# A change to a kernel

A Trainium2 kernel in raw Bass. Each change is traced through the code before it is run; then its result is given, and at the end why.

## The inputs

The reference program's inputs, by name, type and shape:

~~~text
x: float32 [64, 128, 128]
ctx_1024: float32 [64, 77, 128]
mask_Bx1xSxS2_ik1: int32 [64, 1, 128, 77]
L0_xattn_w_out: float32 [128, 128]
L0_xattn_b_out: float32 [128]
L0_ffn_router_w: float32 [16, 128]
L0_ffn_correction_bias: float32 [16]
L0_ffn_gate_w: float32 [16, 128, 32]
L0_ffn_up_w: float32 [16, 128, 32]
L0_ffn_down_w: float32 [16, 32, 128]
L0_ffn_shared_gate_w: float32 [256, 128]
L0_ffn_shared_up_w: float32 [256, 128]
L0_ffn_shared_down_w: float32 [128, 256]
L1_xattn_ln_m_g: float32 [128]
L1_xattn_ln_m_b: float32 [128]
L1_xattn_ln_l_g: float32 [128]
L1_xattn_ln_l_b: float32 [128]
L1_xattn_Wq: float32 [128, 1024]
L1_xattn_Wkv: float32 [128, 2048]
L1_xattn_Wout: float32 [1024, 128]
L1_ffn_w_gate: float32 [384, 128]
L1_ffn_w_up: float32 [384, 128]
L1_ffn_w_down: float32 [128, 384]
~~~

## The kernel

This version passes the check below. Parts that the changes do not touch are left out, as marked.

~~~python
from contextlib import ExitStack
import numpy as np
import concourse.bass as bass
from concourse import mybir
F32 = mybir.dt.float32
F32R = mybir.dt.float32r
BF16 = mybir.dt.bfloat16
I32 = mybir.dt.int32
I16 = mybir.dt.int16
U16 = mybir.dt.uint16
ALU = mybir.AluOpType
ACT = mybir.ActivationFunctionType
AX = mybir.AxisListType
RMAX = bass.bass_isa.ReduceOp.max
P = 128
# ... lines 16 to 60 left out
        at = 4 * self.group + self.k + lag
# ... lines 62 to 92 left out
        self.nc.clear_and_free_semaphores(self.sems)
        self.nc.all_engine_barrier()
    def sb(self, name, shape, dt):
        return self.stack.enter_context(self.nc.sbuf_tensor(name, shape, dt))
    def sem(self, name):
        if self.sems is not None:
            self.sems.append(self.nc.alloc_semaphore(name=name))
            return self.sems[-1]
        return self.stack.enter_context(self.nc.semaphore(name))
def later_weights(T, dram, raw):
    return [(T["tri"], dram["tri"]), (T["expert_rows"], dram["expert_rows"]), (T["blockstart"], dram["blockstart"][:, 0:256]),
            (T["router"], dram["router"]), (T["router_bias"], dram["router_bias"].partition_broadcast(P)),
            (raw["gu"], dram["gate_up"].rearrange("c (s j h) -> c s j h", s=2, j=6)),
            (T["down"], dram["down"].rearrange("(j h) c -> h j c", h=P)),
            (raw["wq"], dram["wq"].rearrange("(j d) c -> d j c", d=P)), (raw["wk"], dram["wk"].rearrange("(j d) c -> d j c", d=P)),
            (raw["wv"], dram["wv"]), (T["w_out1"], dram["w_out1"].rearrange("(j d) c -> d j c", d=P)), (T["ln_cols"], dram["ln_cols"])]
def prepare_weights(nc, T, bank, raw, loaded, count):
    with ExitStack() as stack:
        core = Core(nc, stack)
        wv_hi = core.sem("wv_hi_done")
        gu_hi = core.sem("gate_up_hi_done")
        qk_turned = core.sem("query_and_key_weights_turned")
        wk_hi = core.sem("key_weights_hi_done")
        block = stack.enter_context(nc.Block())
        @block.scalar
        def _(act):
            act.wait_ge(loaded, 16 * count)
            nc.scalar.copy(T["gate_up"][0][:, :, :, :], raw["gu"][:, :, :, :]).then_inc(gu_hi, 1)
            nc.scalar.copy(T["wv"][0][:, :], raw["wv"][:, :]).then_inc(wv_hi, 1)
            for k in range(2):
                act.wait_ge(qk_turned, k + 1)
                nc.scalar.copy(T["wk"][0][:, 4 * k:4 * k + 4, :], bank[k][:, :].rearrange("p (j c) -> p j c", j=4)).then_inc(wk_hi, 1)
            for k in range(2):
                act.wait_ge(qk_turned, k + 3)
                nc.scalar.activation(T["wq"][:, 4 * k:4 * k + 4, :], bank[2 + k][:, :].rearrange("p (j c) -> p j c", j=4), ACT.Copy, scale=64 ** -0.5)
        @block.tensor
        def _(pe):
            pe.wait_ge(loaded, 16 * count)
            for k in range(4):
                w = raw[("wk", "wq")[k // 2]]
                for i in range(4):
                    mm = pe.transpose(bank[k][:, i * P:(i + 1) * P], w[:, 4 * (k % 2) + i, :], T["ident"][:, :])
                mm.then_inc(qk_turned, 1)
        @block.vector
        def _(dve):
            dve.wait_ge(loaded, 16 * count)
            dve.wait_ge(gu_hi, 1)
            nc.vector.tensor_tensor(T["gate_up"][1][:, :, :, :], raw["gu"][:, :, :, :], T["gate_up"][0][:, :, :, :].bitcast(F32), ALU.subtract)
            dve.wait_ge(wv_hi, 1)
            nc.vector.tensor_tensor(T["wv"][1][:, :], raw["wv"][:, :], T["wv"][0][:, :].bitcast(F32), ALU.subtract)
            for k in range(2):
                dve.wait_ge(wk_hi, k + 1)
                nc.vector.tensor_tensor(T["wk"][1][:, 4 * k:4 * k + 4, :], bank[k][:, :].rearrange("p (j c) -> p j c", j=4),
                                        T["wk"][0][:, 4 * k:4 * k + 4, :].bitcast(F32), ALU.subtract)
def load_first(nc, dram, T, bank):
    NB = T["batches"]
    W = T["ffn1"]
    with ExitStack() as stack:
        core = Core(nc, stack)
        raw = [core.sb(f"f1_{n}_raw", [P, 12, 32], F32) for n in ("gate", "up", "down")]
        step = core.sb("f1_weight_step", [P, 3, 12], F32)
        inverse = core.sb("f1_weight_inverse", [P, 3, 12], F32)
        turned = core.sb("f1_weight_turned", [P, 2, 3, P], F32)
        x_in = [core.sem(f"x_in{k}") for k in range(4)]
        w_in = core.sem("f1_weights_in")
# ... lines 158 to 163 stand in the diff
        kept = core.sem("f1_weight_kept")
        hi_ready = core.sem("f1_weight_hi_ready")
        block = stack.enter_context(nc.Block())
        @block.sync
        def _(sp):
            q = NB // 4
            def load_x(k):
                sp.dma_start(T["x"][:, k * q:(k + 1) * q, :],
                             dram["x"][k * q:(k + 1) * q].rearrange("b t c -> t b c")).then_inc(x_in[k], 16)
            load_x(0)
            for k, name in enumerate(("w_gate", "w_up")):
                sp.dma_start(raw[k][:, :, :].rearrange("p (j r) i -> p j (r i)", j=3), dram[name].rearrange("(j p) c -> p j c", p=P)).then_inc(w_in, 16)
            sp.dma_start(raw[2][:, :, :].rearrange("p r i -> p (r i)"), dram["w_down"]).then_inc(w_in, 16)
            load_x(1)
            load_x(2)
            load_x(3)
            sp.dma_start(T["w_out0"][:, :], dram["w_out0"]).then_inc(w_out0_in, 16)
            sp.wait_ge(w_out0_in, 16)
        @block.vector
        def _(dve):
            steps = 0
            def then(instruction):
                nonlocal steps
                instruction.then_inc(chain, 1)
                steps += 1
                dve.wait_ge(chain, steps)
            def statistics(k):
                dve.wait_ge(x_in[k], 16)
                with dve.Fori(k * NB // 16, (k + 1) * NB // 16) as i:
                    for b in range(4):
                        nc.vector.bn_stats(T["x_stats"][:, 4 * i + b, :], T["x"][:, 4 * i + b, :])
            def quantise(k):
                w = raw[k][:, :, :]
                wide = lambda t: t[:, k, :].unsqueeze(2).to_broadcast([P, 12, 32])
                then(nc.vector.tensor_reduce(step[:, k, :], w, AX.X, ALU.max, apply_absolute_value=True))
                then(nc.vector.tensor_scalar(step[:, k, :], step[:, k, :], 1.0 / 7.0, 1e-12, ALU.mult, ALU.max))
                then(nc.vector.reciprocal(inverse[:, k, :], step[:, k, :]))
                then(nc.vector.tensor_tensor(w, w, wide(inverse), ALU.mult))
                then(nc.vector.tensor_scalar(w, w, ROUND, -ROUND, ALU.add, ALU.add))
                then(nc.vector.tensor_scalar(w, w, 7.0, -8.0, ALU.min, ALU.max))
# ... lines 204 to 210 stand in the diff
                quantise(k)
            for k in range(2):
                dve.wait_ge(hi_ready, k + 1)
                nc.vector.tensor_tensor(W["gu"][1][:, k, :, :], turned[:, k, :, :], W["gu"][0][:, k, :, :].bitcast(F32), ALU.subtract)
            for k in range(1, 4):
                statistics(k)
        @block.tensor
        def _(pe):
            for k in range(3):
                pe.wait_ge(chain, 7 * k + 7)
                for j in range(3):
                    mm = pe.transpose(bank[k][:, j * P:(j + 1) * P], raw[k][:, 4 * j:4 * j + 4, :].rearrange("p r i -> p (r i)"), T["ident"][:, :])
# ... lines 223 to 235 stand in the diff
                act.wait_ge(kept, k + 1)
# ... lines 237 to 243 stand in the diff
        n = jobs[0][1].shape[1]
        mean_gap = core.sb(name + "_mean_gap", [P, n], F32)
        var = core.sb(name + "_var", [P, n], F32)
        root = core.sb(name + "_root", [P, n], F32)
        first = core.sb(name + "_first", [P, n], F32)
        step = core.sem(name + "_vector_step")
        var_ready = core.sem(name + "_var_ready")
        rooted = core.sem(name + "_rooted")
        block = stack.enter_context(nc.Block())
        @block.vector
        def _(dve):
            steps, roots = 0, 0
            def then(instruction):
                nonlocal steps
                instruction.then_inc(step, 1)
                steps += 1
                dve.wait_ge(step, steps)
            for stats, mean, rstd, p, twice in jobs:
                gap, v, r, f, m = mean_gap[0:p, :], var[0:p, :], root[0:p, :], first[0:p, :], mean[0:p, :, 0]
                then(nc.vector.tensor_tensor(gap, stats[0:p, :, 1], stats[0:p, :, 4], ALU.subtract))
                then(nc.vector.tensor_tensor(gap, gap, gap, ALU.mult))
                then(nc.vector.tensor_tensor(m, stats[0:p, :, 1], stats[0:p, :, 4], ALU.add))
                then(nc.vector.tensor_scalar(m, m, 0.5, None, ALU.mult))
                then(nc.vector.tensor_tensor(v, stats[0:p, :, 2], stats[0:p, :, 5], ALU.add))
                then(nc.vector.tensor_scalar(gap, gap, 0.25, EPS, ALU.mult, ALU.add))
                then(nc.vector.scalar_tensor_tensor(v, v, 1.0 / P, gap, ALU.mult, ALU.add))
                nc.vector.tensor_scalar(v, v, 0.0, None, ALU.add).then_inc(var_ready, 1)
                roots += 1
                dve.wait_ge(rooted, roots)
                if not twice:
                    then(nc.vector.reciprocal(rstd[0:p, :, 0], r))
                    continue
                then(nc.vector.reciprocal(f, r))
                then(nc.vector.tensor_scalar(v, v, -EPS, None, ALU.add))
                then(nc.vector.tensor_tensor(v, v, f, ALU.mult))
                then(nc.vector.tensor_tensor(v, v, f, ALU.mult))
                nc.vector.tensor_scalar(v, v, EPS, None, ALU.add).then_inc(var_ready, 1)
                roots += 1
                dve.wait_ge(rooted, roots)
                then(nc.vector.reciprocal(r, r))
                then(nc.vector.tensor_tensor(rstd[0:p, :, 0], r, f, ALU.mult))
        @block.scalar
        def _(act):
            roots = 0
            for stats, mean, rstd, p, twice in jobs:
                for _ in range(1 + twice):
                    roots += 1
                    act.wait_ge(var_ready, roots)
                    nc.scalar.activation(root[0:p, :], var[0:p, :], ACT.Sqrt).then_inc(rooted, 1)
def attention0(nc, dram, T, bank, later, loaded):
    NB = T["batches"]
    S = 77
    W = 4 * S
    ROWS = 103
    CHUNKS = (0, ROWS, W - ROWS)
    PIECES = []
    for c, first in enumerate(CHUNKS):
        for i in range(4):
            lo, hi = max(S * i, first + (c == 2)), min(S * i + S, first + ROWS)
            if lo < hi:
                PIECES.append((c, i, lo - first, hi - first, lo - S * i))
    D = 128
    SCALE = float(1.0 / np.sqrt(np.float32(D)))
    with ExitStack() as stack:
        core = Core(nc, stack, clear=True)
# ... lines 309 to 332 left out
        zeroed = core.sem("a0_zeroed")
# ... lines 334 to 360 left out
        TURN, PT, AV, SCORES = bank[0], bank[1:3], bank[3], bank[4:8]
        Y = AV[:, 128:256]
        block = stack.enter_context(nc.Block())
        @block.sync
        def _(sp):
            def load_rows(b, k):
                for c, i, lo, hi, key in PIECES:
                    sp.dma_start(flat[lo:hi, k, c * D:(c + 1) * D], dram["ctx"][b, key:key + hi - lo]).then_inc(flat_in[k], 16)
            def load(b, k, first):
# ... lines 370 to 373 left out
                sp.dma_start(ctx[:, k, :], dram["ctx"][b]).then_inc(ctx_in[k], 16)
                if not first:
                    load_rows(b, k)
            def load_masks(i):
                sp.dma_start(mask[:, :, :], dram["mask"][bass.ds(4 * i, 4)].rearrange("b q s -> q b s")).then_inc(mask_in, 16)
# ... lines 379 to 381 left out
            sp.wait_ge(zeroed, 1)
# ... lines 383 to 397 left out
        def _(pool):
            nc.gpsimd.memset(flat[:, :, :], 0.0).then_inc(zeroed, 1)
            nc.gpsimd.memset(own[:, :, :, :], 0.0).then_inc(zeroed, 1)
            nc.gpsimd.memset(heads[:, :, :], 0.0).then_inc(zeroed, 1)
            pool.wait_ge(zeroed, 3)
            nc.gpsimd.tensor_tensor(heads[:, :, :], heads[:, :, :], T["headmask"][:, :].unsqueeze(2).to_broadcast([P, 4, S]), ALU.add).then_inc(zeroed, 1)
            pool.wait_ge(zeroed, 4)
            def by_head(t, p):
                wait(pool, masked, 4 * (t - 1))
                pool.wait_ge(k_hi_ready, t + 1)
                nc.gpsimd.tensor_tensor(kb_hi[:, p, :].rearrange("p (i s) -> p i s", i=4), k_hi[:, :].bitcast(F32).unsqueeze(1).to_broadcast([P, 4, S]),
                                        heads[:, :, :], ALU.mult).then_inc(kb_ready, 1)
                pool.wait_ge(k_lo_ready, t + 1)
                nc.gpsimd.tensor_tensor(kb_lo[:, p, :].rearrange("p (i s) -> p i s", i=4), k_lo[:, :].bitcast(F32).unsqueeze(1).to_broadcast([P, 4, S]),
                                        heads[:, :, :], ALU.mult).then_inc(kb_ready, 1)
            def values(t, k):
                pool.wait_ge(flat_in[k], 24 * (t - k) + 96)
                wait(pool, av_done, t - 3)
                nc.gpsimd.tensor_tensor(v[:, k, :, :, :].rearrange("s c g (i d) -> s (c g i) d", i=4),
                                        flat[:, k, :].rearrange("s (n d) -> s n d", d=8),
                                        owns[:, :, :, :].rearrange("s c g i -> s (c g i)").unsqueeze(2).to_broadcast([ROWS, 48, 8]), ALU.mult).then_inc(v_ready, 1)
            def scale(n, half, p):
                pool.wait_ge(rden_done, 2 * n + half + 1)
                h = slice(8 * half, 8 * half + 8)
                nc.gpsimd.tensor_tensor(probs[:, p, h, :], probs[:, p, h, :], rden[:, h].unsqueeze(2).to_broadcast([P, 8, S]), ALU.mult).then_inc(scaled, 1)
# ... lines 423 to 436 left out
        def _(dve):
            dve.wait_ge(zeroed, 4)
# ... lines 439 to 445 left out
            def low_keys(t):
# ... lines 447 to 449 left out
                nc.vector.tensor_tensor(k_lo[:, :], TURN[:, P:P + S], k_hi[:, :].bitcast(F32), ALU.subtract).then_inc(k_lo_ready, 1)
            def low_queries(t, p):
                dve.wait_ge(q_hi_ready, t + 1)
                wait(dve, masked, 4 * (t - 1))
                nc.vector.tensor_tensor(q_lo[:, p, :], TURN[:, 0:P], q_hi[:, p, :].bitcast(F32), ALU.subtract).then_inc(q_lo_ready, 1)
# ... lines 455 to 464 left out
            def add(b):
                dve.wait_ge(y_done, b + 1)
                nc.vector.tensor_tensor(T["x"][:, b, :], Y, T["x"][:, b, :], ALU.add).then_inc(x_ready, 1)
# ... lines 468 to 497 left out
            for c, i, lo, hi, _ in PIECES:
                nc.vector.tensor_reduce(own[:, c, :, i:i + 1], T["ident"][0:ROWS, lo:hi].unsqueeze(1), AX.X, ALU.add).then_inc(own_ready, 1)
            dve.wait_ge(own_ready, len(PIECES))
            nc.vector.tensor_copy(owns[:, :, :, :], own[:, :, :, :].to_broadcast([ROWS, 3, 4, 4])).then_inc(owns_ready, 1)
            pipelined_by_four(dve, NB, 3, step)
        @block.scalar
        def _(act):
            nc.scalar.preload_act_table(ACT.Exp)
            act.wait_ge(zeroed, 4)
# ... lines 507 to 512 left out
            def normal_rows(t):
                wait(act, turned, t)
                nc.scalar.activation(xn[:, :], T["x"][:, t, :], ACT.Identity, bias=offset[:, t, :], scale=T["rstd"][:, t, :]).then_inc(xn_ready, 1)
# ... lines 516 to 531 left out
                    keep_probs(last, 0, 1 - k % 2)
                    keep_probs(last, 1, 1 - k % 2)
                if t is not None:
                    high_rows(t, (k + 1) % 2)
                if n is not None:
                    for g in range(4):
                        exponential(n, g, k % 2)
                if ahead is not None:
                    normal_rows(ahead)
                if last is not None:
                    keep_probs(last, 2, 1 - k % 2)
                    keep_probs(last, 3, 1 - k % 2)
                if late is not None:
                    keep_outputs(late)
            act.wait_ge(offset_ready, 1)
            normal_rows(0)
            high_rows(0, 0)
            normal_rows(1)
            pipelined_by_four(act, NB, 3, step)
        @block.tensor
        def _(pe):
            pe.wait_ge(zeroed, 4)
            def turn_rows(t, k):
                pe.wait_ge(xn_ready, t + 1)
                pe.wait_ge(ctx_in[k], 4 * (t - k) + 16)
                wait(pe, q_lo_ready, t)
                wait(pe, k_lo_ready, t)
                pe.transpose(TURN[:, 0:P], xn[:, :], T["ident"][:, :])
                pe.transpose(TURN[:, P:P + S], ctx[:, k, :], T["ident"][0:S, 0:S]).then_inc(turned, 1)
            def scores(n, k, i):
                p = k % 2
                wait(pe, exp_done, 4 * n)
                pe.wait_ge(q_lo_ready, n + 1)
                pe.wait_ge(kb_ready, 2 * n + 2)
                for q, kb, first in ((q_hi, kb_hi, True), (q_hi, kb_lo, False), (q_lo, kb_hi, False)):
                    for g in range(4):
                        d = slice(32 * g, 32 * g + 32)
                        pe.matmul(SCORES[g][:, 0:W], q[d, p, :], kb[d, p, :], start=first, stop=False)
                pe.wait_ge(mask_ready, i + 1)
                for g in range(4):
                    pe.matmul(SCORES[g][:, 0:W].rearrange("p (i s) -> p i s", i=4), T["identb"][:, :],
                              maskb[:, k, :].unsqueeze(1).to_broadcast([P, 4, S]), start=False, stop=True).then_inc(masked, 1)
            def shift(n, g):
                pe.wait_ge(max_done, 4 * n + g + 1)
                pe.matmul(SCORES[g][:, 0:W].rearrange("p (i s) -> p i s", i=4), T["identb"][:, :],
                          negmax[:, 4 * g:4 * g + 4].unsqueeze(2).to_broadcast([P, 4, S]), start=False, stop=True, skip_group_check=True).then_inc(shifted, 1)
            def turn_probs(m, g, p):
                pe.wait_ge(scaled, 2 * m + g // 2 + 1)
                wait(pe, kept, 4 * m + g - 1)
                row = probs[:, p, 4 * g:4 * g + 4, :].rearrange("p i s -> p (i s)")
                for c, first in enumerate(CHUNKS):
                    mm = pe.transpose(PT[g % 2][0:ROWS, c * P:(c + 1) * P], row[:, first:first + ROWS], T["ident"][:, :])
                mm.then_inc(probs_turned, 1)
            def weigh(m, half, k):
                if half == 0:
                    pe.wait_ge(kept, 4 * m + 4)
                    pe.wait_ge(v_ready, m + 1)
                    wait(pe, oT_ready, m)
                    wait(pe, x_ready, m)
                for c in ((0, 1), (2,))[half]:
                    for g in range(4):
                        mm = pe.matmul(AV[32 * g:32 * g + 32, 0:128], v[:, k, c, g, :],
                                       turnedP[:, k % 2, g, c * P:(c + 1) * P], start=(c == 0), stop=(c == 2))
                if half == 1:
# ... lines 596 to 602 stand in the diff
                if n is not None:
                    scores(n, k, batch.group)
                if done is not None:
                    project(done)
                if last is not None:
                    turn_probs(last, 0, 1 - k % 2)
                    turn_probs(last, 1, 1 - k % 2)
                if t is not None:
                    turn_rows(t, (k + 1) % 4)
                if n is not None:
                    shift(n, 0)
                    shift(n, 1)
                if late is not None:
                    weigh(late, 0, (k + 2) % 4)
                if n is not None:
                    shift(n, 2)
                if last is not None:
                    turn_probs(last, 2, 1 - k % 2)
                if late is not None:
                    weigh(late, 1, (k + 2) % 4)
                if n is not None:
                    shift(n, 3)
                if last is not None:
                    turn_probs(last, 3, 1 - k % 2)
            turn_rows(0, 0)
            pipelined_by_four(pe, NB, 3, step)
def ffn0(nc, T, bank):
    NB = T["batches"]
    NG = NB // 4
    BIG = 1e30
    with ExitStack() as stack:
        core = Core(nc, stack, clear=True)
        xT_all = core.sb("f0_xT_all", [P, NG, 512], F32)
        score = core.sb("f0_score", [P, NB + 8, 16], F32)
        score_all(nc, T, bank, xT_all, score)
        rows_r = core.sb("f0_expert_rows_r", [P, 4, P], F32R)
        xT_hi = core.sb("f0_xT_hi", [P, 2, 512], F32R)
        xT_lo = core.sb("f0_xT_lo", [P, 2, 512], F32R)
        combine = core.sb("f0_combine", [P, 4, 8, 16], F32)
        combT = core.sb("f0_combT", [P, 2, 512], F32R)
        silu = core.sb("f0_silu", [P, 2, 512], F32)
        hidden = core.sb("f0_hidden", [P, 2, 6, 512], F32)
        biased = core.sb("f0_biased", [P, 8, 16], F32)
        hi2 = core.sb("f0_pair_max", [P, 32, 2], F32)
        lo2 = core.sb("f0_pair_min", [P, 32, 2], F32)
        best = core.sb("f0_best", [P, 32], F32)
        second = core.sb("f0_second", [P, 32], F32)
        third = core.sb("f0_third", [P, 32], F32)
        over = core.sb("f0_over", [P, 8, 4, 4], F32)
        tie = core.sb("f0_tie", [P, 8, 4, 4], F32)
        left = core.sb("f0_left", [P, 8, 16], F32)
        top8 = core.sb("f0_top8", [P, 8, 8], F32)
        above = core.sb("f0_weight", [P, 8, 16], F32)
        share = core.sb("f0_share", [P, 8, 1], F32)
        zeroed = core.sem("f0_zeroed")
        rows_ready = core.sem("f0_expert_rows_ready")
        route_step = core.sem("f0_route_step")
        hi_ready = core.sem("f0_hi_ready")
        lo_ready = core.sem("f0_lo_ready")
        comb_ready = core.sem("f0_comb_ready")
        comb_turned = core.sem("f0_comb_turned")
        comb_hi_ready = core.sem("f0_comb_hi_ready")
        comb_lo_ready = core.sem("f0_comb_lo_ready")
        gate_done = core.sem("f0_gate_done")
# ... lines 667 to 673 left out
        COMB, GATE, UP, SPREAD, Y = bank[0], bank[2:4], bank[4:6], (bank[1], bank[6]), bank[7]
# ... lines 675 to 677 left out
        def _(pool):
            nc.gpsimd.memset(combine[:, :, :, :], 0.0).then_inc(zeroed, 1)
            nc.gpsimd.memset(rows_r[:, :, :].bitcast(F32), 0.0).then_inc(zeroed, 1)
            nc.gpsimd.memset(score[:, NB:NB + 8, :], 0.0).then_inc(zeroed, 1)
        @block.vector
        def _(dve):
            dve.wait_ge(zeroed, 3)
# ... lines 685 to 688 left out
            def best_pairs(at, base):
                V.tensor_tensor(biased[:, :, :], score[:, at, :], T["router_bias"][:, :].unsqueeze(1).to_broadcast(wide), ALU.add).then_inc(route_step, 1)
# ... lines 691 to 703 left out
            def compare_groups(base):
                dve.wait_ge(route_step, base + 8)
                sums = best[:, :].rearrange("p (b g) -> p b g", g=4)
                mine = sums.unsqueeze(3).to_broadcast([P, 8, 4, 4])
                other = sums.unsqueeze(2).to_broadcast([P, 8, 4, 4])
# ... lines 709 to 711 left out
                V.tensor_tensor(tie[:, :, :, :], tie[:, :, :, :], T["tri"][:, :, :].unsqueeze(1).to_broadcast([P, 8, 4, 4]), ALU.mult).then_inc(route_step, 1)
# ... lines 713 to 719 left out
            def drop_groups(base):
                dve.wait_ge(route_step, base + 14)
                V.tensor_scalar(third[:, :], second[:, :], BIG, -BIG, ALU.mult, ALU.add).then_inc(route_step, 1)
                V.tensor_tensor(groups_of(left), groups_of(biased), second[:, :].unsqueeze(2).to_broadcast([P, 32, 4]), ALU.mult).then_inc(route_step, 1)
                dve.wait_ge(route_step, base + 16)
                V.tensor_tensor(groups_of(left), groups_of(left), third[:, :].unsqueeze(2).to_broadcast([P, 32, 4]), ALU.add).then_inc(route_step, 1)
# ... lines 726 to 729 left out
            def fourth_expert(base):
                dve.wait_ge(route_step, base + 26)
                equal = over[:, :, :, :].rearrange("p b i j -> p b (i j)")
                fourth = top8[:, :, 3:4].to_broadcast(wide)
# ... lines 734 to 739 left out
            def first_of_equals(base):
# ... lines 741 to 743 left out
                V.tensor_tensor(place, place, share[:, :, :].to_broadcast(wide), ALU.add).then_inc(route_step, 1)
# ... lines 745 to 757 left out
            def add(b):
                dve.wait_ge(y_done, b + 1)
                rows = bass.ds(4 * b, 4)
                nc.vector.tensor_tensor(T["x"][:, rows, :], Y[:, :].rearrange("p (k c) -> p k c", k=4), T["x"][:, rows, :], ALU.add).then_inc(x_ready, 1)
# ... lines 762 to 775 left out
            def combine_weights(n, p):
# ... lines 777 to 779 left out
                nc.vector.tensor_tensor(combine[:, :, 0:3, :], above[:, h, :].unsqueeze(2).to_broadcast([P, 4, 3, 16]),
                                        share[:, h, :].unsqueeze(3).to_broadcast([P, 4, 3, 16]), ALU.mult).then_inc(comb_ready, 1)
            def step(late, b, n, t, p):
# ... lines 783 to 799 left out
                if n is not None:
                    dve.wait_ge(hi_ready, n + 1)
                    nc.vector.tensor_tensor(xT_lo[:, q, :], xT_all[:, n, :], xT_hi[:, q, :].bitcast(F32), ALU.subtract).then_inc(lo_ready, 1)
# ... lines 803 to 813 left out
                if n is not None:
                    dve.wait_ge(comb_hi_ready, n + 1)
                    nc.vector.tensor_tensor(combT[32:48, q, :], COMB[32:48, :], combT[32:48, q, :].bitcast(F32), ALU.subtract).then_inc(comb_lo_ready, 1)
# ... lines 817 to 844 left out
        def _(act):
            nc.scalar.preload_act_table(ACT.Silu)
            act.wait_ge(zeroed, 2)
# ... lines 848 to 874 left out
        def _(pe):
# ... lines 876 to 890 left out
            def down(b, k, p):
# ... lines 892 to 895 left out
                for j in range(6):
                    mm = pe.matmul(Y[:, k * P:(k + 1) * P], hidden[:, p, j, k * P:(k + 1) * P], T["down"][:, j, :],
# ... lines 898 to 900 left out
            def step(late, b, n, t, p):
                for j in range(6):
# ... lines 903 to 906 left out
                    if n is not None and j == 1:
                        pe.wait_ge(comb_ready, n + 1)
                        wait(pe, comb_lo_ready, n)
                        for k in range(4):
                            mm = pe.transpose(COMB[:, k * P:(k + 1) * P], combine[:, k, :, :].rearrange("p r e -> p (r e)"), T["ident"][:, :])
                        mm.then_inc(comb_turned, 1)
            pipelined_deep(pe, NG, step)
def score_all(nc, T, bank, xT_all, score):
    NB = T["batches"]
    NG = NB // 4
    with ExitStack() as stack:
        core = Core(nc, stack, clear=True)
# ... lines 919 to 944 left out
        def _(pe):
            def step(b, n, p):
                q = 1 - p
                if n is not None:
                    pe.wait_ge(xn_ready, 4 * n + 4)
                    wait(pe, xT_kept, n - 1)
                    for k in range(4):
                        mm = pe.transpose(TURN[q][:, k * P:(k + 1) * P], xn[:, q, k, :], T["ident"][:, :])
# ... lines 953 to 961 left out
        def _(dve):
            def step(b, n, p):
# ... lines 964 to 966 left out
                for k in range(4):
                    nc.vector.tensor_scalar(xn[:, 1 - p, k, :], T["x"][:, 4 * n + k, :], T["mean"][:, 4 * n + k, :], T["rstd"][:, 4 * n + k, :],
                                            ALU.subtract, ALU.mult).then_inc(xn_ready, 1)
            pipelined(dve, NG, step)
def attention1(nc, dram, T, bank):
# ... lines 972 to 976 left out
    with ExitStack() as stack:
        core = Core(nc, stack, clear=True)
# ... lines 979 to 996 left out
        zeroed = core.sem("a1_zeroed")
# ... lines 998 to 1024 left out
        GB, VB, PT, NUM, SCORES = bank[0], bank[1], bank[2], bank[3], (bank[4:6], bank[6:8])
        Y = NUM[:, 0:P]
# ... lines 1027 to 1034 left out
        def _(sp):
            sp.dma_start(ctx[:, 0, :], dram["ctx"][0]).then_inc(ctx_in[0], 16)
            sp.dma_start(ctx[:, 1, :], dram["ctx"][1]).then_inc(ctx_in[1], 16)
            def park(b):
                sp.wait_ge(x_ready, b + 1)
                sp.dma_start(dram["x_parked"][b], T["x"][:, b, :]).then_inc(parked, 16)
            def load(b, k):
                sp.wait_ge(cn_ready, b - 1)
                sp.dma_start(ctx[:, k, :], dram["ctx"][b]).then_inc(ctx_in[k], 16)
# ... lines 1044 to 1053 left out
        def _(pool):
            nc.gpsimd.memset(kv[:, :, :], 0.0).then_inc(zeroed, 1)
            def scale(n, s):
                pool.wait_ge(rden_done, 8 * n + s + 1)
                nc.gpsimd.tensor_tensor(probs[:, s % 4, :, :], probs[:, s % 4, :, :],
                                        rden[:, 2 * s:2 * s + 2].unsqueeze(2).to_broadcast([P, 2, J]), ALU.mult).then_inc(scaled, 1)
# ... lines 1060 to 1065 left out
        def _(dve):
            dve.wait_ge(zeroed, 1)
# ... lines 1068 to 1079 left out
            def normal_rows(t, p):
                wait(dve, turned, t)
                nc.vector.tensor_scalar(xn[:, :], T["x"][:, t, :], T["mean"][:, t, :], T["rstd"][:, t, :],
                                        ALU.subtract, ALU.mult).then_inc(xn_ready, 1)
                wait(dve, ctx_in[p], t * 8 + 16 - 8 * p)
                nc.vector.tensor_scalar(cn[:, :], ctx[:, p, :], T["ctx_mean"][0:S, t, :], T["ctx_rstd"][0:S, t, :],
                                        ALU.subtract, ALU.mult).then_inc(cn_ready, 1)
# ... lines 1087 to 1094 left out
            def low_rows(t, p):
# ... lines 1096 to 1098 left out
                nc.vector.tensor_tensor(kv_lo[:, p, :], kv[:, p, 0:W], kv_hi[:, p, :].bitcast(F32), ALU.subtract).then_inc(kv_lo_ready, 1)
            def low_queries(n, c):
                dve.wait_ge(q_hi_ready, 2 * n + c + 1)
                wait(dve, scores_done, 4 * n + 2 * c - 2)
                nc.vector.tensor_tensor(q_lo[:, 4 * c:4 * c + 4, :], GB[:, :].rearrange("p (i t) -> p i t", i=4),
                                        q_hi[:, 4 * c:4 * c + 4, :].bitcast(F32), ALU.subtract).then_inc(q_lo_ready, 1)
            def low_keys(n, d):
                dve.wait_ge(k_hi_ready, 4 * n + d + 1)
                wait(dve, scores_done, 4 * n + d - 3)
                nc.vector.tensor_tensor(k_lo[:, 2 * d:2 * d + 2, :], two(GB)[:, :, 0:W],
                                        k_hi[:, 2 * d:2 * d + 2, :].bitcast(F32), ALU.subtract).then_inc(k_lo_ready, 1)
            def add(b):
                dve.wait_ge(y_done, b + 1)
                nc.vector.tensor_tensor(T["x"][:, b, :], Y, T["x"][:, b, :], ALU.add).then_inc(x_ready, 1)
# ... lines 1113 to 1156 left out
        def _(act):
            nc.scalar.preload_act_table(ACT.Exp)
            act.wait_ge(zeroed, 1)
            def exponential(n, s):
                act.wait_ge(max_done, 8 * n + 2 * (s // 2) + 2)
                wait(act, probs_turned, 8 * n + s - 3)
                for e in range(2):
                    h = 2 * s + e
                    x = nc.scalar.activation(probs[:, s % 4, e, :], two(SCORES[s // 2 % 2][e])[:, s % 2, 0:J], ACT.Exp,
                                             bias=negmax[:, s, e:e + 1], accum_out=den[:, h:h + 1])
# ... lines 1167 to 1232 left out
        def _(pe):
            pe.wait_ge(zeroed, 1)
# ... lines 1235 to 1245 left out
            def turn_probs(m, s):
# ... lines 1247 to 1251 left out
                for k, (at, rows) in enumerate(BLOCKS):
                    for i in range(2):
                        mm = pe.transpose(PT[0:rows, (2 * k + i) * P:(2 * k + i + 1) * P], probs[:, s % 4, i, at:at + rows], T["ident"][:, :])
# ... lines 1255 to 1296 left out
            def turn_rows(t):
# ... lines 1298 to 1300 left out
                pe.transpose(GB[:, 0:P], xn[:, :], T["ident"][:, :])
                pe.transpose(GB[:, P:J], cn[:, :], T["ident"][0:S, 0:S]).then_inc(turned, 1)
            def project(b):
                pe.wait_ge(oT_ready, 2 * b + 2)
                for k in range(8):
                    mm = pe.matmul(Y, oT[:, k, :], T["w_out1"][:, k, :], start=(k == 0), stop=(k == 7))
# ... lines 1307 to 1343 left out
def global_scale(nc, name, top, T, bank, parts):
    n = len(parts)
    with ExitStack() as stack:
        core = Core(nc, stack)
# ... lines 1348 to 1361 left out
        def _(dve):
# ... lines 1363 to 1367 left out
            nc.vector.tensor_copy(wide[0:n, :], peak[0:n, :].to_broadcast([n, P])).then_inc(widened, 1)
# ... lines 1369 to 1383 left out
        def _(pe):
            pe.wait_ge(reduced, n)
            pe.transpose(bank[0][0:n, 0:P], row[:, :], T["ident"][:, :]).then_inc(turned, 1)
            pe.wait_ge(widened, 1)
            pe.transpose(bank[1][:, 0:n], wide[0:n, :], T["ident"][0:n, 0:n]).then_inc(spread, 1)
def ffn1(nc, dram, T, bank, out):
    NB = T["batches"]
    NG = NB // 4
    with ExitStack() as kept:
        core = Core(nc, kept)
# ... lines 1394 to 1408 left out
        up = core.sb("f1_up_codes", [P, NG * 3, 512], I16)
# ... lines 1410 to 1417 left out
        project(nc, dram, W, bank, scales, gated, spare, out)
def row_peaks(nc, T):
    with ExitStack() as stack:
        core = Core(nc, stack)
# ... lines 1422 to 1424 left out
        def _(dve):
            top, low, mean, rstd = (T[n][:, :, 0] for n in ("row_max", "row_min", "mean", "rstd"))
            nc.vector.tensor_tensor(top, top, mean, ALU.subtract).then_inc(step, 1)
            nc.vector.tensor_tensor(low, mean, low, ALU.subtract).then_inc(step, 1)
# ... lines 1429 to 1433 left out
def quantise_x(nc, T, W, bank, codes, peaks, scales):
    NG = codes.shape[1]
    with ExitStack() as stack:
        core = Core(nc, stack)
# ... lines 1438 to 1456 left out
        def _(dve):
# ... lines 1458 to 1460 left out
            def step(late, b, n, t, p):
                if b is not None:
                    peak(b, 0)
                if n is not None:
# ... lines 1465 to 1467 left out
                    nc.vector.tensor_tensor(lo[:, 1 - p, :], xq[:, 1 - p, :], hi[:, 1 - p, :].bitcast(F32), ALU.subtract).then_inc(lo_ready, 1)
# ... lines 1469 to 1472 left out
        def _(pool):
            def step(b, n, p):
# ... lines 1475 to 1478 left out
                nc.gpsimd.tensor_tensor(xn[:, 1 - p, :, :], T["x"][:, rows, :], T["mean"][:, rows, :].to_broadcast(wide), ALU.subtract).then_inc(centred, 1)
                pool.wait_ge(centred, n + 1)
                nc.gpsimd.tensor_tensor(xn[:, 1 - p, :, :], xn[:, 1 - p, :, :], T["rstd"][:, rows, :].to_broadcast(wide), ALU.mult).then_inc(normal, 1)
# ... lines 1482 to 1507 left out
        def _(pe):
            def turn(t, p):
                pe.wait_ge(normal, t + 1)
                wait(pe, kept, t - 1)
                for k in range(4):
                    mm = pe.transpose(TURN[p][:, k * P:(k + 1) * P], xn[:, p, k, :], T["ident"][:, :])
# ... lines 1514 to 1530 left out
def gate_and_up(nc, T, W, bank, codes, spare, peaks, scales, gated, up):
    NG = codes.shape[1]
    with ExitStack() as stack:
        core = Core(nc, stack)
# ... lines 1535 to 1551 left out
        GATE, UP = bank[0:3], bank[3:6]
# ... lines 1553 to 1556 left out
        def _(dve):
# ... lines 1558 to 1560 left out
            def split(n, p):
                dve.wait_ge(hi_ready, n + 1)
                nc.vector.tensor_tensor(lo[:, p, :], xq[:, :], hi[:, p, :].bitcast(F32), ALU.subtract).then_inc(lo_ready, 1)
# ... lines 1564 to 1621 left out
        core = Core(nc, stack)
# ... lines 1623 to 1641 left out
def project(nc, dram, W, bank, scales, o, spare, out):
    NG = o.shape[1] // 3
    with ExitStack() as stack:
        core = Core(nc, stack)
# ... lines 1646 to 1654 left out
        Y = bank[0:2]
# ... lines 1656 to 1663 left out
        def _(dve):
# ... lines 1665 to 1669 left out
            def add(b, p):
# ... lines 1671 to 1674 left out
                nc.vector.tensor_tensor(y[:, p, :, :], Y[p][:, :].rearrange("p (k c) -> p k c", k=4), x[:, p, :, :], ALU.add).then_inc(sum_ready, 1)
            def step(b, n, p):
                if n is not None:
                    quantised(n, 1 - p)
                if b is not None:
                    add(b, p)
            pipelined(dve, NG, step)
        @block.tensor
        def _(pe):
            def step(b, n, p):
                if b is None:
                    return
                pe.wait_ge(q_ready, 3 * b + 3)
                wait(pe, sum_ready, b - 1)
                for k in range(4):
                    for j in range(3):
                        mm = pe.matmul(Y[p][:, k * P:(k + 1) * P], q[:, p, j, k * P:(k + 1) * P], W["down"][:, j, :],
                                       start=(j == 0), stop=(j == 2))
                mm.then_inc(y_done, 1)
            pipelined(pe, NG, step)
        @block.sync
        def _(sp):
            rows = lambda t, g: t[bass.ds(4 * g, 4)].rearrange("b t c -> t b c")
            def load(g, p):
                sp.dma_start(x[:, p, :, :], rows(dram["x_parked"], g)).then_inc(x_in[p], 16)
            def store(g, p):
                sp.wait_ge(sum_ready, g + 1)
                sp.dma_start(rows(out, g), y[:, p, :, :]).then_inc(stored[p], 16)
            load(0, 0)
            load(1, 1)
            if NG > 2:
                with sp.Fori(0, NG // 2 - 1) as i:
                    for p in range(2):
                        store(2 * i + p, p)
                        load(2 * i + 2 + p, p)
            store(NG - 2, 0)
            store(NG - 1, 1)
            for p in range(2):
                sp.wait_ge(stored[p], 16 * (NG // 2))
def build(nc, dram, out, stop_after=9):
    NB = dram["x"].shape[0]
    with ExitStack() as top:
        core = Core(nc, top)
        psum = top.enter_context(nc.psum_tensor("bank", [P, 8, 512], F32))
        bank = [psum[:, k, :] for k in range(8)]
        T = {
            "batches": NB,
            "psum": psum,
            "x": core.sb("x", [P, max(NB, 64), P], F32),
            "ident": core.sb("ident", [P, P], F32),
            "identb": core.sb("identb", [P, P], BF16),
            "x_stats": core.sb("x_stats", [P, NB, 6], F32),
            "ctx_stats": core.sb("ctx_stats", [P, NB, 6], F32),
            "mean": core.sb("x_mean", [P, NB, 1], F32),
            "ctx_mean": core.sb("ctx_mean", [P, NB, 1], F32),
            "rstd": core.sb("x_rstd", [P, NB, 1], F32),
            "ctx_rstd": core.sb("ctx_rstd", [P, NB, 1], F32),
            "row_max": core.sb("x_row_max", [P, NB, 1], F32),
            "row_min": core.sb("x_row_min", [P, NB, 1], F32),
            "ffn1": {"gu": (core.sb("f1_gate_up_hi", [P, 2, 3, P], F32R), core.sb("f1_gate_up_lo", [P, 2, 3, P], F32R)),
                     "down": core.sb("f1_down", [P, 3, P], F32)},
        }
        with ExitStack() as mid:
            core = Core(nc, mid)
            T.update({
                "headmask": core.sb("headmask", [P, 4], F32),
# ... lines 1741 to 1754 stand in the diff
                "wk": (core.sb("wk_hi", [P, 8, P], F32R), core.sb("wk_lo", [P, 8, P], F32R)),
            })
            load_first(nc, dram, T, bank)
            x_rows = (T["x_stats"], T["mean"], T["rstd"], P)
            ctx_rows = (T["ctx_stats"], T["ctx_mean"], T["ctx_rstd"], 77)
            row_scales(nc, "rows0", [x_rows + (False,)])
            with ExitStack() as early:
                core = Core(nc, early)
                raw = {"wq": core.sb("wq_by_dim", [P, 8, P], F32), "wk": core.sb("wk_by_dim", [P, 8, P], F32),
                       "wv": core.sb("wv_raw", [P, 1024], F32), "gu": core.sb("gate_up_raw", [P, 2, 6, P], F32)}
                loaded = core.sem("later_weights_in")
                later = later_weights(T, dram, raw)
                attention0(nc, dram, T, bank, later, loaded)
                prepare_weights(nc, T, bank, raw, loaded, len(later))
            if stop_after >= 2:
                row_scales(nc, "rows1", [x_rows + (False,)])
                ffn0(nc, T, bank)
            if stop_after >= 3:
                row_scales(nc, "rows2", [x_rows + (True,), ctx_rows + (False,)])
                attention1(nc, dram, T, bank)
        if stop_after >= 4:
            row_scales(nc, "rows3", [x_rows + (False,)])
            ffn1(nc, dram, T, bank, out)
            return
        with ExitStack() as s:
            done = s.enter_context(nc.semaphore("dump"))
            blk = s.enter_context(nc.Block())
            @blk.sync
            def _(sp):
                sp.dma_start(out.rearrange("b t c -> t b c"), T["x"][:, 0:NB, :]).then_inc(done, 16)
                sp.wait_ge(done, 16)
def kernel(**inputs):
    import numpy as _np
    import concourse.bacc as _bacc
    from concourse import mybir as _mybir
    from concourse.bass_utils import run_bass_kernel_spmd as _run
    a = {k: _np.asarray(v) for k, v in inputs.items()}
    nb = a["x"].shape[0]
    rows = _np.arange(128)
    tri = _np.tril(_np.ones((4, 4), _np.float32), -1)
    start = (_np.arange(1024) % 16 != 0).astype(_np.float32)
    by_c = lambda w: w.transpose(1, 0, 2).reshape(128, 512)
    arrays = {
        "x": a["x"], "ctx": a["ctx_1024"], "mask": a["mask_Bx1xSxS2_ik1"].reshape(nb, 128, 77),
        "w_out0": a["L0_xattn_w_out"].T, "b_out0": a["L0_xattn_b_out"],
        "router": a["L0_ffn_router_w"].T, "router_bias": a["L0_ffn_correction_bias"],
        "gate_up": _np.concatenate([a["L0_ffn_shared_gate_w"].T, by_c(a["L0_ffn_gate_w"]),
                                    a["L0_ffn_shared_up_w"].T, by_c(a["L0_ffn_up_w"])], axis=1),
        "down": _np.concatenate([a["L0_ffn_shared_down_w"].T, a["L0_ffn_down_w"].reshape(512, 128)], axis=0),
        "ln_cols": _np.stack([a["L1_xattn_ln_l_g"], a["L1_xattn_ln_l_b"], a["L1_xattn_ln_m_g"], a["L1_xattn_ln_m_b"]], axis=1),
        "wq": a["L1_xattn_Wq"].T, "wk": a["L1_xattn_Wkv"][:, :1024].T, "wv": a["L1_xattn_Wkv"][:, 1024:],
        "w_out1": a["L1_xattn_Wout"],
        "w_gate": a["L1_ffn_w_gate"], "w_up": a["L1_ffn_w_up"], "w_down": a["L1_ffn_w_down"],
        "ident": _np.eye(128, dtype=_np.float32),
        "headmask": (rows[:, None] // 8 % 4 == _np.arange(4)[None, :]).astype(_np.float32),
        "groupmask": (rows[:, None] // 32 == _np.arange(4)[None, :]).astype(_np.float32),
        "tri": _np.ascontiguousarray(_np.broadcast_to(tri, (128, 4, 4))),
        "blockstart": _np.ascontiguousarray(_np.broadcast_to(start, (128, 1024))),
        "expert_rows": _np.stack([(_np.arange(48)[:, None] % 32 == 4 * j + rows[None, :] // 32) for j in range(4)], axis=1).astype(_np.float32),
    }
    arrays = {k: _np.ascontiguousarray(v) for k, v in arrays.items()}
    nc = _bacc.Bacc("TRN2", target_bir_lowering=False, num_devices=1)
    dram = {k: nc.dram_tensor(f"in_{k}", v.shape, _mybir.dt.from_np(v.dtype), kind="ExternalInput").ap() for k, v in arrays.items()}
    out = nc.dram_tensor("out_x", (nb, 128, 128), _mybir.dt.from_np(_np.dtype("float32")), kind="ExternalOutput").ap()
    dram["x_parked"] = nc.dram_tensor("x_parked", (nb, 128, 128), _mybir.dt.float32, kind="Internal").ap()
    build(nc, dram, out)
    r = _run(nc, [{f"in_{k}": v for k, v in arrays.items()}], core_ids=[0])
    return r.results[0]["out_x"]
~~~

## The check

Each version is built for the chip and then run in the instruction-level simulator with its race detector on. The run must end, and the outputs must be finite and agree with the reference within bounds. A version can fail by a data race, a semaphore race, a deadlock, NaN or inf, wrong values, a read of memory that it has not written, or a refusal by the build. The simulator fills memory that was never written with NaN and refuses most reads of bytes that still belong to an earlier tile.

## Change 1, to the kernel above

~~~diff
--- before.py
+++ after.py
@@ -158,6 +158,8 @@
         ident_in = core.sem("ident_in")
         first_in = core.sem("first_weights_in")
         w_out0_in = core.sem("w_out0_in")
+        bias = core.sb("bout_rest", [P, P], F32)
+        part = core.sem("bout_part_done")
         zeroed = core.sem("zeroed")
         chain = core.sem("f1_weight_step_done")
         turn_done = core.sem("f1_weight_turn_done")
@@ -204,7 +206,15 @@
                 then(nc.vector.tensor_tensor(w, w, wide(step), ALU.mult))
             dve.wait_ge(ident_in, 16)
             nc.vector.tensor_copy(T["identb"][:, :], T["ident"][:, :])
-            nc.vector.tensor_copy(T["onerow_f"][:, :], T["ident"][:, 0:1].to_broadcast([P, P]))
+            nc.vector.memset(T["ones_b"][:, :], 1.0)
+            dve.wait_ge(first_in, 64)
+            nc.vector.tensor_copy(T["bout_parts"][:, :], bias[:, :]).then_inc(part, 1)
+            dve.wait_ge(part, 1)
+            nc.vector.tensor_tensor(bias[32:P, :], bias[32:P, :], T["bout_parts"][32:P, :], ALU.subtract).then_inc(part, 1)
+            dve.wait_ge(part, 2)
+            nc.vector.tensor_copy(T["bout_parts"][32:P, :], bias[32:P, :]).then_inc(part, 1)
+            dve.wait_ge(part, 3)
+            nc.vector.tensor_tensor(T["bout_parts"][64:P, :], bias[64:P, :], T["bout_parts"][64:P, :], ALU.subtract)
             statistics(0)
             dve.wait_ge(w_in, 48)
             for k in range(3):
@@ -223,13 +233,14 @@
                 mm.then_inc(turn_done, 1)
         @block.gpsimd
         def _(pool):
-            nc.gpsimd.memset(T["bout_row"][:, :], 0.0).then_inc(zeroed, 1)
+            nc.gpsimd.memset(bias[:, :], 0.0).then_inc(zeroed, 1)
         @block.scalar
         def _(act):
             act.dma_start(T["ident"][:, :], dram["ident"]).then_inc(ident_in, 16)
             act.dma_start(T["headmask"][:, :], dram["headmask"]).then_inc(first_in, 16)
             act.wait_ge(zeroed, 1)
-            act.dma_start(T["bout_row"][0:1, :], dram["b_out0"].unsqueeze(0)).then_inc(first_in, 16)
+            for k in range(3):
+                act.dma_start(bias[32 * k:32 * k + 1, :], dram["b_out0"].unsqueeze(0)).then_inc(first_in, 16)
             for k in range(2):
                 act.wait_ge(turn_done, k + 1)
                 nc.scalar.copy(turned[:, k, :, :], bank[k][:, 0:384].rearrange("p (j c) -> p j c", j=3)).then_inc(kept, 1)
@@ -237,7 +248,7 @@
                 nc.scalar.copy(W["gu"][0][:, k, :, :], turned[:, k, :, :]).then_inc(hi_ready, 1)
             act.wait_ge(turn_done, 3)
             nc.scalar.copy(W["down"][:, :, :], bank[2][:, 0:384].rearrange("p (j c) -> p j c", j=3))
-            act.wait_ge(first_in, 32)
+            act.wait_ge(first_in, 64)
 def row_scales(nc, name, jobs):
     with ExitStack() as stack:
         core = Core(nc, stack)
@@ -596,7 +607,7 @@
                     mm.then_inc(av_done, 1)
             def project(m):
                 pe.wait_ge(oT_ready, m + 1)
-                pe.matmul(Y, T["onerow_f"][:, :], T["bout_row"][:, :], start=True, stop=False)
+                pe.matmul(Y, T["ones_b"][:, :], T["bout_parts"][:, :], start=True, stop=False)
                 pe.matmul(Y, oT[:, :], T["w_out0"][:, :], start=False, stop=True).then_inc(y_done, 1)
             def step(batch, k):
                 done, late, last, n, t = batch(-3), batch(-2), batch(-1), batch(0), batch(1)
@@ -1741,14 +1752,14 @@
                 "tri": core.sb("tri", [P, 4, 4], F32),
                 "blockstart": core.sb("blockstart", [P, 256], F32),
                 "expert_rows": core.sb("expert_rows", [48, 4, P], F32),
-                "onerow_f": core.sb("onerow_f", [P, P], F32),
+                "ones_b": core.sb("ones_b", [P, P], BF16),
                 "wv": (core.sb("wv_hi", [P, 1024], F32R), core.sb("wv_lo", [P, 1024], F32R)),
                 "gate_up": (core.sb("gate_up_hi", [P, 2, 6, P], F32R), core.sb("gate_up_lo", [P, 2, 6, P], F32R)),
                 "down": core.sb("down", [P, 6, P], F32),
                 "router": core.sb("router", [P, 16], F32),
                 "router_bias": core.sb("router_bias", [P, 16], F32),
                 "w_out0": core.sb("w_out0", [P, P], F32),
-                "bout_row": core.sb("bout_row", [P, P], F32),
+                "bout_parts": core.sb("bout_parts", [P, P], BF16),
                 "w_out1": core.sb("w_out1", [P, 8, P], F32),
                 "ln_cols": core.sb("ln_cols", [P, 4], F32),
                 "wq": core.sb("wq", [P, 8, P], F32),
~~~

### Trace

1. The diff, hunk by hunk.
 - `load_first` gains `bias` [128,128] F32 and semaphore `part`.
 - DVE: the fp32 `onerow_f` copy goes. New are a memset of `ones_b`, a wait for `first_in` at 64, and four instructions that build `bout_parts` (BF16).
 - Pool: the memset moves from `bout_row` to `bias`.
 - Act: one bias DMA becomes three, to partitions 0, 32 and 64.
 - Act: the last `first_in` wait goes from 32 to 64.
 - PE in `project`: the bias matmul takes `ones_b` and `bout_parts`.
 - `build`: two F32 tensors become BF16 ones.

2. Count of `first_in`. The increments are `headmask` 16 and three trips of `act.dma_start(bias[32 * k:32 * k + 1, :], ...)`, 3 x 16 = 48, total 64. Could a wait be met by a mixture of unfinished DMAs? The Trainium skill (DMA: Bandwidth & Descriptors) warns that two DMAs in flight on one semaphore fill each other's counts, so only the full count is meaningful. Both waits, on DVE and on Act, ask for 64, which is the whole total, so no subset meets them. The shared semaphore is safe.

3. Zero fill against DMA. Pool does `nc.gpsimd.memset(bias[:, :], 0.0).then_inc(zeroed, 1)` over all 128 partitions. Act has `act.wait_ge(zeroed, 1)` before the loop, so rows 0, 32 and 64 are written after the zeros land. Rows between stay 0. DVE waits only on `first_in`: is the memset ordered before its read? Each bias DMA is issued after `zeroed` reached 1, and 64 needs all of them, so the memset is ordered through Act. Every byte of `bias` is written before the first read.

4. Deadlock. DVE now waits for `first_in` before `statistics(0)` and `quantise`. Act issues `ident`, `headmask`, then waits `zeroed`, then issues the three bias DMAs, all before `act.wait_ge(turn_done, k + 1)`. Pool waits on nothing. So 64 arrives without anything from DVE or PE. There is no cycle.

5. The DVE chain, by values. Let b be the bias.
 - `tensor_copy(bout_parts, bias)`: rows 0, 32, 64 = hi = bf16(b), others 0; `part` 1.
 - After wait 1, `bias[32:P] - bout_parts[32:P]`: rows 32 and 64 of `bias` = b - hi; `part` 2.
 - After wait 2, copy of `bias[32:P]` to bf16: rows 32 and 64 = mid; `part` 3.
 - After wait 3, `bout_parts[64:P] = bias[64:P] - bout_parts[64:P]`: row 64 = b - hi - mid = lo, in bf16.
 Rows 65 to 127 compute 0 - 0 = 0. Row 0 is outside both slices and keeps hi.

6. Hazards within that chain. The skill's VectorE page says a DRAIN does not make a same-engine read-after-write safe. Each dependent pair here has a `part` increment on the producer and a wait before the consumer: 1, 2, 3. The write-after-read of `bias` by the first subtraction against the first copy is also under wait 1. In the last line the output equals `in1` at the same addresses, element by element, and `tensor_tensor` has no mode that splits the tensor across both ports. No increment exists on the last instruction, so who orders it before PE?

7. The reader is `project` in `attention0`, a later Block. Between them stand the end of `load_first`'s block and the `row_scales` block. The removed `onerow_f` copy and the retained `identb` copy likewise carry no increment. DVE also goes on to the `chain` increments, and PE reads only two blocks later. `ones_b` stands under the same ordering. Nothing printed leaves the access open.

8. Operand legality. Both `tensor_tensor` inputs start together, at partition 32 in one line and at 64 in the other, so the skill's hang rule for inputs in different quadrants is not met. F32 and BF16 mix as elementwise operands, computed in fp32 internally. Is an access of 96 partitions from partition 32 allowed for `bias[32:P, :]`? No printed line has another such span: `combT[32:48]` and `AV[32 * g:32 * g + 32]` stay within one quadrant. The Trainium skill does not say how many partitions may follow a given start, so this point is open and costs certainty.

9. The matmul. `ones_b` is [128 K, 128 M] and `bout_parts` [128 K, 128 N], both BF16, so each output is the sum over rows: hi + mid + lo. Three bf16 pieces hold about 24 bits of b, so the loss is tiny. Products with 1.0 are exact and accumulate in fp32. `start=True` on this matmul clears the bits; the fp32 `oT` matmul then adds with `start=False`. Could the dtype change within a group matter? `scores` shows the F32R matmuls followed by `identb`/`maskb` ones in one group, and PSUM receives fp32 in both. `Y` and its columns are unchanged.

10. Names and space. All uses of the old names shown are replaced: DVE, Pool, Act and PE. `mid` shrinks by 2 x 256 bytes per partition and `load_first` grows by 512, so its total is level. `bias` is freed when `load_first` ends, after its DMAs are awaited and its block closes.

11. Weighing. Counts, ordering and arithmetic close. The riskiest new access is the unsignalled last write of `bout_parts`, closed by the block end before `attention0`. The only remaining doubt is a refusal of the 96-partition slices from partition 32, which no printed line establishes. The forecast is a pass, with a build refusal as the chief alternative.

Verdict before the run: it passes the check (chance of passing: 58 in 100).

### Result

The version was refused by the build.

~~~text
AssertionError: TensorTensor input 0 (bout_rest) accesses 96 partitions starting at partition 32; an SBUF/PSUM operand of a non-DMA instruction must start at partition 0 (up to 128 partitions), 64 (up to 64) or 32 or 96 (up to 32)
  line 1831, in kernel: build(nc, dram, out)
  line 1768, in build: load_first(nc, dram, T, bank)
  line 184, in load_first: @block.vector
  line 213, in _: nc.vector.tensor_tensor(bias[32:P, :], bias[32:P, :], T["bout_parts"][32:P, :], ALU.subtract).then_inc(part, 1)
~~~

## Trying a fix

Step 8 left this open, and the build closes it: `bias[32:P, :]`, input 0 (bout_rest), spans 96 partitions from 32, where at most 32 may follow. The copy two lines on slips alike. The pieces must lie in allowed spans; rows 0, 64 and 96 give that with unchanged counts.

~~~diff
--- before.py
+++ after.py
@@ -211,9 +211,9 @@
             nc.vector.tensor_copy(T["bout_parts"][:, :], bias[:, :]).then_inc(part, 1)
             dve.wait_ge(part, 1)
-            nc.vector.tensor_tensor(bias[32:P, :], bias[32:P, :], T["bout_parts"][32:P, :], ALU.subtract).then_inc(part, 1)
+            nc.vector.tensor_tensor(bias[64:P, :], bias[64:P, :], T["bout_parts"][64:P, :], ALU.subtract).then_inc(part, 1)
             dve.wait_ge(part, 2)
-            nc.vector.tensor_copy(T["bout_parts"][32:P, :], bias[32:P, :]).then_inc(part, 1)
+            nc.vector.tensor_copy(T["bout_parts"][64:P, :], bias[64:P, :]).then_inc(part, 1)
             dve.wait_ge(part, 3)
-            nc.vector.tensor_tensor(T["bout_parts"][64:P, :], bias[64:P, :], T["bout_parts"][64:P, :], ALU.subtract)
+            nc.vector.tensor_tensor(T["bout_parts"][96:P, :], bias[96:P, :], T["bout_parts"][96:P, :], ALU.subtract)
             statistics(0)
             dve.wait_ge(w_in, 48)
@@ -240,5 +240,5 @@
             act.dma_start(T["headmask"][:, :], dram["headmask"]).then_inc(first_in, 16)
             act.wait_ge(zeroed, 1)
-            for k in range(3):
+            for k in (0, 2, 3):
                 act.dma_start(bias[32 * k:32 * k + 1, :], dram["b_out0"].unsqueeze(0)).then_inc(first_in, 16)
             for k in range(2):
~~~

The spans become 64 partitions from 64 and 32 from 96, both allowed. Row 0 keeps hi, row 64 gets mid and row 96 gets lo, so the matmul sums the same three pieces. Three DMAs still bring `first_in` to 64, and the `part` waits are unchanged. No space is added. The remaining risk is a fault hidden behind the refusal, such as the bf16 and fp32 matmuls sharing one group. Chance of passing: 88 in 100.

The patched version passed the check.

The run confirms that the patched version builds and passes the check; it was not run on a chip. The patch cures the fault for the check. It adds no wait and gives up neither an overlap nor a part of the change: row 32 stays zero and row 96 carries the low piece. Rows 0, 32 and 64 could also stay if the refused subtraction and the copy after it were each split into `[32:64]` and `[64:P]`; no run tested that.

## Why change 1 failed

The rule that decides comes from the message: a compute operand's start partition bounds its partition count, and the refused start has the smallest bound, one quadrant. Before the change these lines were protected because the bias needed no arithmetic: `nc.gpsimd.memset(T["bout_row"][:, :], 0.0)` and the matmul took all partitions from 0, and the row itself was written by a DMA, which the rule exempts.

On a chip. The build refuses this version, so no program exists and nothing reaches a chip.

The trace in hindsight. Step 8 left the deciding point open, and the weighing of it in step 11 went wrong. Step 8 asked about "96 partitions from partition 32", then step 11 let the verdict go to a pass. The span was taken as probably legal without support: the printed sub-slices that step 8 cites, such as `combT[32:48, q, :]`, stay within one quadrant. Step 8 did name the right operand and step 11 made a refusal the chief alternative. Step 11 was wrong to call the unsignalled last write of `bout_parts` the riskiest new access; the 96-partition slices were.

Step 7 rests the order of that last write on a block end; the patched version keeps the write without an increment and passes, so it was not the failure. The counts of step 2, 16 + 48 = 64, hold, and the patched version keeps three bias DMAs.

To carry over. When a change slices a compute operand on the partition axis, work out start and count for every operand: the builder allows up to 128 from 0, 64 from 64, and 32 from 32 or 96.
